# A change to a kernel

A Trainium2 kernel in raw Bass. Each change is traced through the code before it is run; then its result is given, and at the end why.

## The inputs

From the reference program:

~~~python
kernel_name = 'mk_adj_preln_d2_adj_r2_321b0d'
_drawn_inputs = setup_inputs
def setup_inputs(seed: int=0):
    np.random.seed(seed)
    _w = jnp.asarray
    def _rec_inputs():
        import jax
        import jax.numpy as jnp
        _gk = jax.random.key(seed)
        x = -0.0002928 + 1 * jax.random.normal(jax.random.fold_in(_gk, 1), (8, 1024, 128), jnp.float32)
        _a = jax.random.bernoulli(jax.random.fold_in(_gk, 2), 0.015625, (8, 1024, 1024))
        adj = _a.astype(jnp.int32)
        return (x, adj)
    x, adj = _rec_inputs()
    def _L0_gnn_setup():
        import jax, jax.numpy as jnp
        import numpy as np
        IN_F = 128
        OUT_F = 128
        ALPHA = 0.2
        def _xavier(key, shape, gain=1.414):
            fan_in, fan_out = (shape[0], shape[1])
            limit = gain * np.sqrt(6.0 / (fan_in + fan_out))
            return jax.random.uniform(key, shape, jnp.float32, -limit, limit)
        key = jax.random.key(seed)
        k1, k2, k3, k4 = jax.random.split(key, 4)
        B, N = (8, 1024)
        h = jax.random.normal(k1, (B, N, IN_F), jnp.float32)
        adj = jax.random.randint(k2, (B, N, N), 0, 2, jnp.int32)
        W = _xavier(k3, (IN_F, OUT_F))
        a = _xavier(k4, (2 * OUT_F, 1))
        return {'h': h, 'adj': adj, 'W': W, 'a': a}
    _L0_gnn_all = _L0_gnn_setup()
    _L0_gnn_in = {k: v for k, v in _L0_gnn_all.items() if k in ('W', 'a')}
    del _L0_gnn_all
    def _L1_gnn_setup():
        import jax, jax.numpy as jnp
        import numpy as np
        NEG_INF = -1000000000.0
        LEAKY_SLOPE = 0.2
        key = jax.random.key(seed)
        k1, k2, k3, k4 = jax.random.split(key, 4)
        B, N, D_in, D_out = (8, 1024, 128, 128)
        x = jax.random.normal(k1, (B, N, D_in), dtype=jnp.float32)
        adj_matrix = jax.random.randint(k2, (B, N, N), 0, 2, dtype=jnp.int32)
        W = jax.random.normal(k3, (D_out, D_in), dtype=jnp.float32) / np.sqrt(D_in)
        a = jax.random.normal(k4, (1, 2 * D_out), dtype=jnp.float32) / np.sqrt(2 * D_out)
        return {'x': x, 'adj_matrix': adj_matrix, 'W': W, 'a': a}
    _L1_gnn_all = _L1_gnn_setup()
    _L1_gnn_in = {k: v for k, v in _L1_gnn_all.items() if k in ('W', 'a')}
    del _L1_gnn_all
    return {'x': x, 'adj': adj, 'L0_gnn_W': _L0_gnn_in['W'], 'L0_gnn_a': _L0_gnn_in['a'], 'L1_gnn_W': _L1_gnn_in['W'], 'L1_gnn_a': _L1_gnn_in['a']}
def setup_inputs(seed=0):
    import zlib
    import numpy as np
    out = dict(_drawn_inputs(seed))
    spreads = {}
    factors = {}
    for name, (base, spread) in spreads.items():
        noise = np.random.default_rng([zlib.crc32(name.encode()), seed]).standard_normal(out[name].shape)
        drawn = base * np.exp(spread * noise) if base else spread * noise
        out[name] = jnp.asarray(drawn.astype(out[name].dtype))
    for name, factor in factors.items():
        out[name] = (out[name] * factor).astype(out[name].dtype)
    return out
~~~

## The kernel

This version passes the check below. Parts that the changes do not touch are left out, as marked.

~~~python
from contextlib import ExitStack
import concourse.bass as bass
from concourse import mybir
P = 128
F32 = mybir.dt.float32
I32 = mybir.dt.int32
ALU = mybir.AluOpType
ACT = mybir.ActivationFunctionType
AX_X = mybir.AxisListType.X
SLOPE = 0.2
EPS = 1e-5
EMPTY = 2.0 ** -112
Q_SCALE = 2.0 ** 80
def gat_two_layers(nc, x, adj, w0, w0t, a0, w1, w1t, a1, r_rows, out):
    B, T, _, N = adj.shape
    D = x.shape[2]
    C = D + 1
    E = D + 2
    BANK = 512
    NB = 3
    LAST = 2 * B - 1
# ... lines 22 to 29 stand in the diff
    xv = x.rearrange("b (p t) d -> b p (t d)", t=T)
    ov = out.rearrange("b (p t) d -> b p (t d)", t=T)
    with ExitStack() as ctx:
        def sb(name, shape, dt=F32):
            return ctx.enter_context(nc.sbuf_tensor(name, shape, dt))
        def ps(name, shape):
            return ctx.enter_context(nc.psum_tensor(name, shape, F32))
        def sem(name):
            return ctx.enter_context(nc.semaphore(name))
        ident = sb("ident", [P, P])
        neg_half = sb("neg_half", [P, T])
        gate = sb("gate", [P, 1])
        rT = sb("rT", [T, P])
        act_gate = sb("act_gate", [P, 1])
        w_ext = sb("w_ext", [P, 2, E])
        w_tr = sb("w_tr", [P, 2, D])
        a_cols = sb("a_cols", [P, 2, 2])
        adj_sb = sb("adj_sb", [P, SLOTS * T * N], I32)
        x0 = sb("x0", [P, SLOTS * T * D])
        x1 = sb("x1", [P, SLOTS * T * D])
        stats = sb("stats", [P, T, 6])
        mean2 = sb("mean2", [P, T])
        mdiff = sb("mdiff", [P, T])
        m2sum = sb("m2sum", [P, T])
        negmean = sb("negmean", [P, T])
        shift = sb("shift", [P, T])
# ... lines 56 to 61 stand in the diff
        wh = sb("wh", [P, 2, T, C])
        ecol = sb("ecol", [P, T, 2])
        emax = sb("emax", [P, 1])
        cmax = sb("cmax", [P, 1])
        zrow = sb("zrow", [P, T])
        args = sb("args", [P, 3, T])
        sqr = sb("sqr", [P, 2, 3, T])
        row_r = sb("row_r", [P, 2, N])
        uniform = sb("uniform", [P, 2, C])
        pbuf = sb("pbuf", [P, T, N])
        accs = sb("accs", [P, T, C])
        rec = sb("rec", [P, T])
        hp = sb("hp", [P, T, D])
        ex = sb("ex", [P, T * D])
# ... lines 76 to 86 stand in the diff
        adj_in = [sem(f"adj_in{t}") for t in range(T)]
        const_set = sem("const_set")
        wa_done = sem("wa_done")
        wext_ready = sem("wext_ready")
        bn_done = sem("bn_done")
        halves_done = sem("halves_done")
        mean_ready = sem("mean_ready")
        vareps_ready = sem("vareps_ready")
        rstd_ready = sem("rstd_ready")
        shift_ready = sem("shift_ready")
        xn_ready = sem("xn_ready")
        tr_done = sem("tr_done")
        hT_ready = sem("hT_ready")
        prj_done = sem("prj_done")
        e_copied = sem("e_copied")
        wh_ready = sem("wh_ready")
        emax_ready = sem("emax_ready")
# ... lines 104 to 108 left out
        q_ready = sem("q_ready")
        r_spread = sem("r_spread")
        row0_ready = sem("row0_ready")
# ... lines 112 to 115 left out
        p_ready = sem("p_ready")
# ... lines 117 to 125 left out
        x1_ready = sem("x1_ready")
        out_stored = sem("out_stored")
        def wait_x(eng, b):
            if isinstance(b, int) and b < SLOTS:
                if b == 0:
                    eng.wait_ge(x_half, 16)
                eng.wait_ge(x_first[b], 16)
# ... lines 133 to 139 stand in the diff
            return x_at(buf, b).rearrange("p (t d) -> p t d", t=T)
        def adj_at(b, t):
            return adj_sb[:, bass.ds((b % SLOTS) * (T * N) + t * N, N)]
        def schedule(eng, stage, setup, last):
            def pair(b):
                stage(2 * b + 3, 1, 1, b, (0, b + 2), 0, (1, b + 1))
                stage(2 * b + 4, 0, 0, b + 3, (1, b), 1, (0, b + 4))
# ... lines 147 to 159 left out
        def first(n):
            return isinstance(n, int) and n == 0
        def stage_of_layer1(b):
            return LAST - 1 if isinstance(b, int) and b == B - 2 else 2 * b + 3
        def norm_is_late(n):
            return isinstance(n, int) and n in NORM_LATE
        block = ctx.enter_context(nc.Block())
        @block.sync
        def _(sp):
            def load_adj(b, t):
                sp.dma_start(adj_at(b, t), adj[b, t]).then_inc(adj_in[t], 16)
            def later_x(b):
                sp.wait_ge(x1_ready, b - SLOTS + 1)
                if not isinstance(b, int) or b > SLOTS:
                    sp.wait_ge(x_in, 16 * (b - SLOTS))
                sp.dma_start(x_at(x0, b), xv[b]).then_inc(x_in, 16)
            def next_adj(b, tiles):
                for t in tiles:
                    sp.wait_ge(adj_in[t], 16 * b)
                    load_adj(b, t)
            def later_adj(b, tiles):
                for t in tiles:
                    sp.wait_ge(p_ready, T * (2 * b + 3) + t + 1)
                    load_adj(b + SLOTS, t)
            def write_r(m):
                sp.wait_ge(rT_ready, m)
                sp.dma_start(r_rows, rT[:, :]).then_inc(r_written, 16)
            def spread_row(m, g):
                sp.wait_ge(r_written, 16 * m)
                sp.dma_start(row_r[:, g, :],
                             r_rows.rearrange("t p -> (t p)").partition_broadcast(P)
                             ).then_inc(row_in, 16)
            def load_row(m, g):
                write_r(m)
                spread_row(m, g)
# ... lines 195 to 210 stand in the diff
            next_adj(1, [4])
            spread_row(1, 1)
            next_adj(1, range(5, T))
            next_adj(2, range(5))
            load_row(2, 0)
            next_adj(2, range(5, T))
            later_x(3)
# ... lines 218 to 228 left out
            with sp.Fori(0, B - 5) as b:
# ... lines 230 to 236 left out
            for k in range(NB):
                sp.wait_ge(last_ready, k + 1)
                lo, hi = k * NB * D, (k * NB + tiles_in[k]) * D
                sp.dma_start(ov[B - 1][:, lo:hi],
                             x_at(x1, B - 1)[:, lo:hi]).then_inc(out_stored, 16)
            sp.wait_ge(out_stored, 16 * (B - 1 + NB))
        @block.gpsimd
# ... lines 244 to 258 stand in the diff
                nc.gpsimd.affine_select(out=ident[:, :], in_=ident[:, :],
                                        compare_op=ALU.not_equal, fill=1.0, base=0,
                                        pattern=[[-1, P]], channel_multiplier=1).then_inc(const_set, 1)
# ... lines 262 to 286 stand in the diff
                                     accum_out=hsum[:, :]).then_inc(hT_ready, 1)
            def exps(m, g):
                act.wait_ge(args_ready, m + 1)
                nc.scalar.activation(sqr[:, g, :, :], args[:, :, :], ACT.Exp).then_inc(sqr_ready, 1)
# ... lines 291 to 304 stand in the diff
                    act.wait_ge(r_turned, m)
                    nc.scalar.activation(rT[:, :], tp[0:T, 0:P], ACT.Copy).then_inc(rT_ready, 1)
            def scale_accs(e):
                if not (isinstance(e, int) and e == 0):
                    act.wait_ge(hp_free, e)
                act.wait_ge(rec_ready, e + 1)
                for t in range(T):
                    op = nc.scalar.activation(hp[:, t, :], accs[:, t, 0:D], ACT.Copy,
                                              scale=rec[:, t:t + 1])
                op.then_inc(hp_ready, 1)
            def elu_exp(e, b):
                act.wait_ge(hp_ready, e + 1)
                nc.scalar.activation(ex[:, :], hp[:, :, :].rearrange("p t d -> p (t d)"),
                                     ACT.Exp).then_inc(ex_ready, 1)
                act.wait_ge(ex_ready, b + 1)
                nc.scalar.activation(ex[:, :], ex[:, :], ACT.Relu, bias=1.0,
# ... lines 321 to 342 stand in the diff
                        elu_exp(n - 1, epi[1])
# ... lines 344 to 385 stand in the diff
                dve.wait_ge(prj_done, m + 1)
                full = prj[:, 0:2, 0:NB * E].rearrange("p b (s e) -> p b s e", e=E)[:, :, :, D:E]
                nc.vector.tensor_copy(ecol[:, 0:2 * NB, :].rearrange("p (b s) e -> p b s e", b=2),
                                      full).then_inc(e_copied, 1)
                part = prj[:, 2, 0:tiles_in[2] * E].rearrange("p (s e) -> p s e", e=E)[:, :, D:E]
                nc.vector.tensor_copy(ecol[:, 2 * NB:T, :], part).then_inc(e_copied, 1)
                nc.vector.tensor_scalar(uniform[:, g, 0:D], USUM, EMPTY, None,
# ... lines 393 to 398 stand in the diff
                dve.wait_ge(cmax_ready, m + 1)
                nc.vector.tensor_scalar(zrow[:, :], ecol[:, :, 0], cmax[:, 0:1], 0.0, ALU.add,
                                        ALU.max).then_inc(z_ready, 1)
                nc.vector.tensor_scalar(args[:, 0, :], ecol[:, :, 1], cmax[:, 0:1], 1.0 - SLOPE,
                                        ALU.subtract, ALU.mult)
                nc.vector.tensor_scalar(args[:, 1, :], ecol[:, :, 1], cmax[:, 0:1], SLOPE,
                                        ALU.subtract, ALU.mult)
                dve.wait_ge(z_ready, m + 1)
                nc.vector.tensor_scalar(args[:, 2, :], zrow[:, :], SLOPE - 1.0, None,
                                        ALU.mult).then_inc(args_ready, 1)
            def mask(n, g, l, b, t):
                if l == 0:
# ... lines 411 to 424 stand in the diff
                if k == 0 and not (isinstance(e, int) and e == 0):
                    dve.wait_ge(hp_ready, e)
                dve.wait_ge(acc_done, NB * e + k + 1)
                w = tiles_in[k]
                nc.vector.tensor_tensor(
                    accs[:, k * NB:k * NB + w, :],
                    acc[:, k, 0:w * C].rearrange("p (s c) -> p s c", c=C),
                    uniform[:, g, :].unsqueeze(1).to_broadcast([P, w, C]),
                    ALU.add).then_inc(acc_copied, 1)
            def take_acc(e, g):
                for k in range(NB):
                    copy_acc(e, g, k)
                dve.wait_ge(acc_copied, NB * e + NB)
                nc.vector.reciprocal(rec[:, :], accs[:, :, D]).then_inc(rec_ready, 1)
            def add_hp(e, l, b):
                hp_row = hp[:, :, :].rearrange("p t d -> p (t d)")
                if l == 0:
                    dve.wait_ge(elu_ready, b + 1)
                    if not isinstance(b, int) or b >= SLOTS:
                        dve.wait_ge(out_stored, 16 * (b - SLOTS + 1))
                    nc.vector.scalar_tensor_tensor(x_at(x1, b), hp_row, 0.0, ex[:, :], ALU.max,
                                                   ALU.subtract).then_inc(hp_free, 1)
                else:
                    dve.wait_ge(hp_ready, e + 1)
                    nc.vector.tensor_tensor(x_at(x1, b), hp_row, x_at(x1, b),
                                            ALU.add).then_inc(hp_free, 1)
            def add_x0(e, l, b):
                if l == 0:
                    dve.wait_ge(hp_free, e + 1)
# ... lines 454 to 483 stand in the diff
                        mask(n, g, l, b, t)
                def residual(*parts):
                    if epi is not None:
                        for part in parts:
                            part(n - 1, *epi)
                def layernorm():
                    if norm is not None:
                        statistics(n + 2, *norm)
                        moments(n + 2)
                def prep_e():
                    if prep is not None:
                        copy_e(n + 1, 1 - g)
                def prep_args():
# ... lines 497 to 507 stand in the diff
                    take_acc(n - 1, 1 - g)
                    masks(2, 3, 4)
                    residual(add_hp)
                    masks(5, 6, 7)
                    return
                masks(*range(TAKE_AFTER + 1))
                take_acc(n - 1, 1 - g)
                prep_e()
                masks(4)
                prep_args()
                if norm_is_late(n):
                    residual(add_hp, add_x0)
                    layernorm()
                    masks(5, 6, 7)
                else:
                    layernorm()
                    masks(5)
                    residual(add_hp)
                    masks(6)
                    residual(add_x0)
                    masks(7)
            def last():
                x = x3_at(x1, B - 1)
                for k, w in enumerate(tiles_in):
                    lo = k * NB
                    copy_acc(LAST, 1, k)
                    dve.wait_ge(acc_copied, NB * LAST + k + 1)
                    nc.vector.reciprocal(rec[:, lo:lo + w], accs[:, lo:lo + w, D]).then_inc(rec_ready, 1)
                    dve.wait_ge(rec_ready, LAST + k + 1)
                    for t in range(lo, lo + w):
                        op = nc.vector.scalar_tensor_tensor(x[:, t, :], accs[:, t, 0:D],
                                                            rec[:, t:t + 1], x[:, t, :],
                                                            ALU.mult, ALU.add)
                    op.then_inc(last_ready, 1)
# ... lines 542 to 566 stand in the diff
                                     skip_group_check=True)
                nc.tensor.matmul(USUM, hsum[:, 0:1].to_broadcast([P, P]), w_ext[:, l, 0:D],
                                 start=False, stop=True, skip_group_check=True).then_inc(prj_done, 1)
            def spread_emax(m):
                pe.wait_ge(emax_ready, m + 1)
                nc.tensor.transpose(tp[:, 0:P], emax[:, 0:1].to_broadcast([P, P]),
                                    ident[:, :]).then_inc(emax_spread, 1)
            def spread_r(g):
                pe.wait_ge(sqr_ready, 1)
                for t in range(T):
                    mm = nc.tensor.transpose(tp[:, t * P:(t + 1) * P],
                                             sqr[:, g, 2, t:t + 1].to_broadcast([P, P]), ident[:, :])
                    if t % 4 == 3:
                        mm.then_inc(r_spread, 1)
            def turn_r(m, g):
                pe.wait_ge(sqr_ready, m + 1)
                nc.tensor.transpose(tp[0:T, 0:P], sqr[:, g, 2, :],
                                    ident[:, :]).then_inc(r_turned, 1)
            def keep_warm(count):
# ... lines 586 to 592 stand in the diff
                    pe.wait_ge(p_half, 1)
                else:
                    pe.wait_ge(p_ready, T * n + t + 1)
                for i, (k, s) in enumerate(bank_of):
                    if halved and i == T // 2:
                        pe.wait_ge(p_ready, 1)
                    if t == 0 and s == 0 and not (isinstance(n, int) and n == 0):
                        pe.wait_ge(acc_copied, NB * (n - 1) + k + 1)
                    mm = nc.tensor.matmul(acc[:, k, s * C:(s + 1) * C],
                                          pbuf[:, t, i * P:(i + 1) * P], wh[:, g, t, :],
                                          start=(t == 0 and s == 0), stop=(t == T - 1),
                                          skip_group_check=True)
                    if t == T - 1 and s == tiles_in[k] - 1:
                        mm.then_inc(acc_done, 1)
                if t == TAKE_AFTER:
                    mm.then_inc(p_used, 1)
            def attend_last(n, g):
                pe.wait_ge(wh_ready, T * n + T)
                for k, w in enumerate(tiles_in):
                    for t in range(LAST_SPLIT, T):
                        if k == 0:
                            pe.wait_ge(p_ready, T * n + t + 1)
                        for s in range(w):
                            i = k * NB + s
                            mm = nc.tensor.matmul(acc[:, k, s * C:(s + 1) * C],
                                                  pbuf[:, t, i * P:(i + 1) * P], wh[:, g, t, :],
                                                  start=False, stop=(t == T - 1),
                                                  skip_group_check=True)
                    mm.then_inc(acc_done, 1)
            def setup():
                pe.wait_ge(const_set, 4)
                keep_warm(WARM[0])
                pe.wait_ge(w_in, 96)
                for l in range(2):
                    mm = nc.tensor.matmul(prj[:, 0, 2 * l:2 * l + 2], w_tr[:, l, :], a_cols[:, l, :],
# ... lines 628 to 654 stand in the diff
                    tiles(*range(LAST_SPLIT))
                    attend_last(n, g)
                else:
                    project(n + 1, prep)
                    tiles(0)
                    spread_emax(n + 1)
                    tiles(1, 2)
                    turn_r(n + 1, 1 - g)
                    tiles(3, 4, 5, 6)
                    if norm is not None:
                        transposes(n + 2)
                    tiles(7)
            schedule(pe, stage, setup, lambda: None)
def kernel(x, adj, L0_gnn_W, L0_gnn_a, L1_gnn_W, L1_gnn_a):
# ... lines 669 to 675 left out
    w0, w1 = np.asarray(L0_gnn_W), np.asarray(L1_gnn_W)
    ins = {
        "x": x, "adj": adj,
        "w0": w0, "w0t": w0.T, "a0": np.asarray(L0_gnn_a).reshape(2, d).T,
        "w1": w1.T, "w1t": w1, "a1": np.asarray(L1_gnn_a).reshape(2, d).T,
# ... lines 681 to 693 left out
~~~

## The check

Each version is built for the chip and then run in the instruction-level simulator with its race detector on. The run must end, and the outputs must be finite and agree with the reference within bounds. A version can fail by a data race, a semaphore race, a deadlock, NaN or inf, wrong values, a read of memory that it has not written, or a refusal by the build. The simulator fills memory that was never written with NaN and refuses most reads of bytes that still belong to an earlier tile. The race detector takes semaphore waits and drains, with what follows from them, as order. Queue order serves between TensorE's matmuls and transposes, except in the row-tile case below; on another engine it does not order a compute instruction's write after an earlier compute instruction's read, whatever the distance. It also counts as data races, when nothing orders them, two engines on one PSUM bank and 32-partition quadrant, reads included; two matmuls from different row tiles of one tiling mode into one bank and quadrant; and two Pool instructions in which different Q7 cores both read or both write the same 16 partitions, the cores being counted from each operand's start partition. A wait on an engine's compute instruction covers its earlier compute instructions. Most reads of SBUF or PSUM bytes last written under another tensor's name are refused, padding included.

## Change 1, to the kernel above

~~~diff
--- before.py
+++ after.py
@@ -22,8 +22,8 @@
     SLOTS = 3
     TAKE_AFTER = 3
     LAST_SPLIT = T // 2
-    DVE_SHARE = 5
-    WARM = (24, 10, 8, 8, 10)
+    HALF = T // 2
+    WARM = (24, 6, 4, 3)
     NORM_LATE = (1, LAST - 2)
     bank_of = [(i // NB, i % NB) for i in range(T)]
     tiles_in = [NB, NB, T - 2 * NB]
@@ -56,6 +56,8 @@
         between = sb("between", [P, T])
         vareps = sb("vareps", [P, T])
         rstd = sb("rstd", [P, T])
+        rstd0 = sb("rstd0", [P, T])
+        q_rstd = sb("q_rstd", [P, T])
         xn = sb("xn", [P, T, D])
         hT = sb("hT", [P, T * P])
         hsum = sb("hsum", [P, 1])
@@ -76,11 +78,23 @@
         acc = ps("acc", [P, NB, BANK])
         prj = ps("prj", [P, NB, BANK])
         tp = ps("tp", [P, 2 * BANK])
+        HSUM0 = acc[:, NB - 1, 0:1]
         USUM = prj[:, NB - 1, tiles_in[-1] * E:tiles_in[-1] * E + D]
         w_in = sem("w_in")
         x_half = sem("x_half")
+        bn_half = sem("bn_half")
+        mean0_sum = sem("mean0_sum")
+        mean0_ready = sem("mean0_ready")
+        pool_halves = sem("pool_halves")
+        pool_means = sem("pool_means")
+        rstd0_ready = sem("rstd0_ready")
         xn_dve = sem("xn_dve")
-        row0_dve = sem("row0_dve")
+        tr_half = sem("tr_half")
+        hT_dve = sem("hT_dve")
+        hsum_done = sem("hsum_done")
+        hsum_ready = sem("hsum_ready")
+        usum_done = sem("usum_done")
+        q_rstd_ready = sem("q_rstd_ready")
         p_half = sem("p_half")
         x_first = [sem(f"x_first{b}") for b in range(SLOTS)]
         x_in = sem("x_in")
@@ -133,7 +147,7 @@
             else:
                 eng.wait_ge(x_in, 16 * (b - SLOTS + 1))
         def xn_before(m):
-            return T * m - DVE_SHARE
+            return T * m - HALF
         def x_at(buf, b):
             return buf[:, bass.ds((b % SLOTS) * (T * D), T * D)]
         def x3_at(buf, b):
@@ -195,16 +209,15 @@
             def store(b):
                 sp.wait_ge(hp_free, stage_of_layer1(b) + 1)
                 sp.dma_start(ov[b], x_at(x1, b)).then_inc(out_stored, 16)
-            half = T * D // 2
-            sp.dma_start(x0[:, 0:half], xv[0][:, 0:half]).then_inc(x_half, 16)
-            sp.dma_start(x0[:, half:2 * half], xv[0][:, half:2 * half]).then_inc(x_first[0], 16)
+            sp.dma_start(x0[:, 0:HALF * D], xv[0][:, 0:HALF * D]).then_inc(x_half, 16)
+            sp.dma_start(w_tr[:, 0, :], w0t).then_inc(w_in, 16)
+            sp.dma_start(a_cols[:, 0, :], a0).then_inc(w_in, 16)
+            sp.dma_start(w_ext[:, 0, 0:D], w0).then_inc(w_in, 16)
             sp.dma_start(x_at(x0, 1), xv[1]).then_inc(x_first[1], 16)
-            for l, (w, wt, a) in enumerate(((w0, w0t, a0), (w1, w1t, a1))):
-                sp.dma_start(w_tr[:, l, :], wt).then_inc(w_in, 16)
-                sp.dma_start(a_cols[:, l, :], a).then_inc(w_in, 16)
-                sp.dma_start(w_ext[:, l, 0:D], w).then_inc(w_in, 16)
+            for t in range(HALF):
+                load_adj(0, t)
             sp.dma_start(x_at(x0, 2), xv[2]).then_inc(x_first[2], 16)
-            for t in range(T):
+            for t in range(HALF, T):
                 load_adj(0, t)
             next_adj(1, range(4))
             write_r(1)
@@ -244,15 +257,36 @@
         def _(pool):
             def normaliser(m):
                 pool.wait_ge(vareps_ready, m + 1)
-                if not isinstance(m, int) or m > 0:
+                if not isinstance(m, int) or m > 1:
                     pool.wait_ge(xn_ready, xn_before(m))
-                if isinstance(m, int) and m == 1:
-                    pool.wait_ge(xn_dve, DVE_SHARE)
                 nc.gpsimd.tensor_tensor(rstd[:, :], vareps[:, :], neg_half[:, :],
                                         ALU.pow).then_inc(rstd_ready, 1)
-                pool.wait_ge(rstd_ready, m + 1)
+                pool.wait_ge(rstd_ready, m)
                 nc.gpsimd.tensor_tensor(shift[:, :], negmean[:, :], rstd[:, :],
                                         ALU.mult).then_inc(shift_ready, 1)
+            def variance(m):
+                pool.wait_ge(bn_done, m + 1)
+                nc.gpsimd.tensor_tensor(mdiff[:, :], stats[:, :, 1], stats[:, :, 4],
+                                        ALU.subtract).then_inc(pool_halves, 1)
+                nc.gpsimd.tensor_tensor(m2sum[:, :], stats[:, :, 2], stats[:, :, 5],
+                                        ALU.add).then_inc(pool_halves, 1)
+                pool.wait_ge(pool_halves, 3 * m + 2)
+                nc.gpsimd.tensor_tensor(between[:, :], mdiff[:, :], mdiff[:, :],
+                                        ALU.mult).then_inc(pool_means, 1)
+                nc.gpsimd.tensor_scalar(m2sum[:, :], m2sum[:, :], D * EPS, 1.0 / D, ALU.add,
+                                        ALU.mult).then_inc(pool_means, 1)
+                pool.wait_ge(pool_means, 4 * m + 2)
+                nc.gpsimd.tensor_scalar(between[:, :], between[:, :], 0.25, None,
+                                        ALU.mult).then_inc(pool_means, 1)
+                pool.wait_ge(pool_means, 4 * m + 3)
+                nc.gpsimd.tensor_tensor(vareps[:, :], m2sum[:, :], between[:, :],
+                                        ALU.add).then_inc(vareps_ready, 1)
+            def centre(m):
+                nc.gpsimd.tensor_tensor(mean2[:, :], stats[:, :, 1], stats[:, :, 4],
+                                        ALU.add).then_inc(pool_halves, 1)
+                pool.wait_ge(pool_halves, 3 * m)
+                nc.gpsimd.tensor_scalar(negmean[:, :], mean2[:, :], -0.5, None,
+                                        ALU.mult).then_inc(pool_means, 1)
             def setup():
                 nc.gpsimd.memset(ident[:, :], 0.0).then_inc(const_set, 1)
                 pool.wait_ge(const_set, 1)
@@ -262,25 +296,45 @@
                 nc.gpsimd.memset(neg_half[:, :], -0.5).then_inc(const_set, 1)
                 nc.gpsimd.memset(uniform[:, :, D:C], EMPTY * N).then_inc(const_set, 1)
                 pool.wait_ge(const_set, 4)
-                normaliser(0)
+                variance(0)
+                pool.wait_ge(vareps_ready, 1)
+                nc.gpsimd.tensor_tensor(rstd0[:, :], vareps[:, :], neg_half[:, :],
+                                        ALU.pow).then_inc(rstd0_ready, 1)
+                pool.wait_ge(rstd0_ready, 1)
+                pool.wait_ge(xn_ready, HALF)
+                pool.wait_ge(xn_dve, HALF)
+                pool.wait_ge(bn_done, 2)
+                centre(1)
+                variance(1)
                 normaliser(1)
-                normaliser(2)
             def stage(n, g, l, b, epi, prep, norm):
-                if norm is not None and not first(n):
+                if norm is not None:
                     normaliser(n + 2)
             schedule(pool, stage, setup, lambda: None)
         @block.scalar
         def _(act):
             def normalise(m, l, b):
-                if not isinstance(m, int) or m > 0:
-                    act.wait_ge(tr_done, m)
-                act.wait_ge(shift_ready, m + 1)
+                act.wait_ge(tr_done, m)
+                act.wait_ge(shift_ready, m)
                 nc.scalar.activation(act_gate[:, :], shift[:, 0:1], ACT.Copy)
                 src = x3_at(x1 if l else x0, b)
-                for t in range(DVE_SHARE if isinstance(m, int) and m == 0 else 0, T):
+                for t in range(T):
                     nc.scalar.activation(xn[:, t, :], src[:, t, :], ACT.Identity,
                                          bias=shift[:, t:t + 1],
                                          scale=rstd[:, t:t + 1]).then_inc(xn_ready, 1)
+            def centre_first():
+                act.wait_ge(mean0_ready, 1)
+                src = x3_at(x0, 0)
+                for t in range(HALF):
+                    nc.scalar.activation(xn[:, t, :], src[:, t, :], ACT.Relu,
+                                         bias=negmean[:, t:t + 1]).then_inc(xn_ready, 1)
+            def copy_hT_first():
+                act.wait_ge(tr_half, 1)
+                nc.scalar.activation(hT[:, 0:HALF * P], tp[:, 0:HALF * P],
+                                     ACT.Copy).then_inc(hT_ready, 1)
+            def copy_hsum_first():
+                act.wait_ge(hsum_done, 1)
+                nc.scalar.activation(hsum[:, :], HSUM0, ACT.Copy).then_inc(hsum_ready, 1)
             def copy_hT(m):
                 act.wait_ge(tr_done, m + 1)
                 nc.scalar.activation(hT[:, :], tp[:, :], ACT.Relu,
@@ -291,14 +345,24 @@
                 act.wait_ge(sqr_ready, m + 1)
                 nc.scalar.mul(wh[:, g, :, D], sqr[:, g, 1, :], Q_SCALE).then_inc(q_ready, 1)
             def scale_wh(m, g, tiles):
-                act.wait_ge(q_ready, m + 1)
+                first_batch = isinstance(m, int) and m == 0
+                if first_batch:
+                    act.wait_ge(q_rstd_ready, 1)
+                    if tiles[-1] >= 2 * NB:
+                        act.wait_ge(e_copied, 3)
+                else:
+                    act.wait_ge(q_ready, m + 1)
                 for t in tiles:
                     k, s = bank_of[t]
+                    scale = q_rstd[:, t:t + 1] if first_batch else wh[:, g, t, D:C]
                     nc.scalar.activation(wh[:, g, t, 0:D], prj[:, k, s * E:s * E + D], ACT.Copy,
-                                         scale=wh[:, g, t, D:C]).then_inc(wh_ready, 1)
+                                         scale=scale).then_inc(wh_ready, 1)
             def copy_r(m, g):
                 if isinstance(m, int) and m == 0:
-                    act.wait_ge(r_spread, 1)
+                    act.wait_ge(r_spread, 2)
+                    nc.scalar.activation(row_r[:, g, N // 2:N], tp[:, N // 2:N],
+                                         ACT.Copy).then_inc(row0_ready, 1)
+                    act.wait_ge(p_half, 1)
                     nc.scalar.activation(row_r[:, g, 0:N // 2], tp[:, 0:N // 2],
                                          ACT.Copy).then_inc(row0_ready, 1)
                 else:
@@ -321,22 +385,34 @@
                                      scale=-1.0).then_inc(elu_ready, 1)
             def rows(m, g):
                 exps(m, g)
-                if isinstance(m, int) and m == 0:
-                    scale_wh(m, g, range(2))
-                    copy_r(m, g)
-                    scale_wh(m, g, range(2, T))
-                else:
-                    scale_wh(m, g, range(4))
-                    copy_r(m, g)
-                    scale_wh(m, g, range(4, T))
+                scale_wh(m, g, range(4))
+                copy_r(m, g)
+                scale_wh(m, g, range(4, T))
             def setup():
-                normalise(0, 0, 0)
-                copy_hT(0)
+                half = slice(HALF * D, T * D)
+                nc.scalar.dma_start(x0[:, half], xv[0][:, half]).then_inc(x_first[0], 16)
+                nc.scalar.dma_start(w_tr[:, 1, :], w1t).then_inc(w_in, 16)
+                nc.scalar.dma_start(a_cols[:, 1, :], a1).then_inc(w_in, 16)
+                nc.scalar.dma_start(w_ext[:, 1, 0:D], w1).then_inc(w_in, 16)
+                centre_first()
+                copy_hT_first()
+                exps(0, 0)
+                copy_hsum_first()
+                scale_wh(0, 0, range(1))
+                copy_r(0, 0)
+                scale_wh(0, 0, range(1, 3))
                 normalise(1, 0, 1)
-                rows(0, 0)
+                scale_wh(0, 0, range(3, T - 1))
                 copy_hT(1)
-                normalise(2, 0, 2)
+                scale_wh(0, 0, range(T - 1, T))
             def stage(n, g, l, b, epi, prep, norm):
+                if first(n):
+                    exps(1, 1 - g)
+                    copy_r(1, 1 - g)
+                    normalise(2, *norm)
+                    scale_wh(1, 1 - g, range(T))
+                    copy_hT(2)
+                    return
                 if epi is not None:
                     scale_accs(n - 1)
                     if epi[0] == 0:
@@ -344,42 +420,63 @@
                 if prep is not None:
                     rows(n + 1, 1 - g)
                 if norm is not None:
-                    if not first(n):
-                        normalise(n + 2, *norm)
+                    normalise(n + 2, *norm)
                     copy_hT(n + 2)
             schedule(act, stage, setup, lambda: None)
         @block.vector
         def _(dve):
+            def means_first(lo, hi, k):
+                dve.wait_ge(bn_half, 1) if k == 0 else dve.wait_ge(bn_done, 1)
+                nc.vector.tensor_tensor(mean2[:, lo:hi], stats[:, lo:hi, 1], stats[:, lo:hi, 4],
+                                        ALU.add).then_inc(mean0_sum, 1)
+                dve.wait_ge(mean0_sum, k + 1)
+                nc.vector.tensor_scalar(negmean[:, lo:hi], mean2[:, lo:hi], -0.5, None,
+                                        ALU.mult).then_inc(mean0_ready, 1)
+            def statistics_first():
+                src = x3_at(x0, 0)
+                dve.wait_ge(x_half, 16)
+                nc.vector.memset(gate[:, :], 0.0)
+                for t in range(HALF):
+                    st = nc.vector.bn_stats(stats[:, t, :], src[:, t, :])
+                st.then_inc(bn_half, 1)
+                means_first(0, HALF, 0)
+                dve.wait_ge(x_first[0], 16)
+                nc.vector.memset(gate[:, :], 0.0)
+                for t in range(HALF, T):
+                    st = nc.vector.bn_stats(stats[:, t, :], src[:, t, :])
+                st.then_inc(bn_done, 1)
+                means_first(HALF, T, 1)
+                dve.wait_ge(mean0_ready, 2)
+                for t in range(HALF, T):
+                    nc.vector.tensor_scalar(xn[:, t, :], src[:, t, :], negmean[:, t:t + 1], 0.0,
+                                            ALU.add, ALU.max).then_inc(xn_dve, 1)
             def statistics(m, l, b):
                 if l:
                     dve.wait_ge(x1_ready, b + 1)
-                elif isinstance(b, int) and b == 0:
-                    dve.wait_ge(x_half, 16)
                 else:
                     wait_x(dve, b)
+                if isinstance(m, int) and m <= 2:
+                    dve.wait_ge(vareps_ready, m)
                 nc.vector.memset(gate[:, :], 0.0)
                 src = x3_at(x1 if l else x0, b)
                 for t in range(T):
-                    if l == 0 and isinstance(b, int) and b == 0 and t == T // 2:
-                        dve.wait_ge(x_first[0], 16)
                     st = nc.vector.bn_stats(stats[:, t, :], src[:, t, :])
                 st.then_inc(bn_done, 1)
             def moments(m):
                 dve.wait_ge(bn_done, m + 1)
-                if not isinstance(m, int) or m > 0:
-                    dve.wait_ge(shift_ready, m)
+                dve.wait_ge(shift_ready, m - 1)
                 nc.vector.tensor_tensor(mdiff[:, :], stats[:, :, 1], stats[:, :, 4],
                                         ALU.subtract).then_inc(halves_done, 1)
                 nc.vector.scalar_tensor_tensor(m2sum[:, :], stats[:, :, 2], D * EPS, stats[:, :, 5],
                                                ALU.add, ALU.add).then_inc(halves_done, 1)
                 nc.vector.tensor_tensor(mean2[:, :], stats[:, :, 1], stats[:, :, 4],
                                         ALU.add).then_inc(halves_done, 1)
-                dve.wait_ge(halves_done, 3 * m + 3)
+                dve.wait_ge(halves_done, 3 * m - 3)
                 nc.vector.scalar_tensor_tensor(between[:, :], mdiff[:, :], 0.25, mdiff[:, :],
                                                ALU.mult, ALU.mult).then_inc(mean_ready, 1)
                 nc.vector.tensor_scalar(negmean[:, :], mean2[:, :], -0.5, None,
                                         ALU.mult).then_inc(mean_ready, 1)
-                dve.wait_ge(mean_ready, 2 * m + 2)
+                dve.wait_ge(mean_ready, 2 * m - 2)
                 nc.vector.scalar_tensor_tensor(vareps[:, :], m2sum[:, :], 1.0 / D, between[:, :],
                                                ALU.mult, ALU.add).then_inc(vareps_ready, 1)
             def copy_e(m, g):
@@ -393,6 +490,23 @@
                                         ALU.mult).then_inc(e_copied, 1)
                 dve.wait_ge(e_copied, 3 * m + 3)
                 nc.vector.tensor_reduce(emax[:, :], ecol[:, :, 1], AX_X, ALU.max).then_inc(emax_ready, 1)
+            def copy_e_first():
+                dve.wait_ge(prj_done, 1)
+                dve.wait_ge(rstd0_ready, 1)
+                for lo, hi, k0, k1 in ((0, 2 * NB, 0, 2), (2 * NB, T, 2, NB)):
+                    w = (hi - lo) // (k1 - k0)
+                    raw = prj[:, k0:k1, 0:w * E].rearrange("p b (s e) -> p b s e", e=E)[:, :, :, D:E]
+                    by = rstd0[:, lo:hi].rearrange("p (b s) -> p b s", b=k1 - k0)
+                    nc.vector.tensor_tensor(
+                        ecol[:, lo:hi, :].rearrange("p (b s) e -> p b s e", b=k1 - k0), raw,
+                        by.unsqueeze(3).to_broadcast([P, k1 - k0, w, 2]),
+                        ALU.mult).then_inc(e_copied, 1)
+                dve.wait_ge(e_copied, 2)
+                nc.vector.tensor_reduce(emax[:, :], ecol[:, :, 1], AX_X, ALU.max).then_inc(emax_ready, 1)
+            def uniform_first():
+                dve.wait_ge(usum_done, 1)
+                nc.vector.tensor_scalar(uniform[:, 0, 0:D], USUM, EMPTY, None,
+                                        ALU.mult).then_inc(e_copied, 1)
             def exp_args(m):
                 dve.wait_ge(emax_spread, m + 1)
                 nc.vector.tensor_reduce(cmax[:, :], tp[:, 0:P], AX_X, ALU.max).then_inc(cmax_ready, 1)
@@ -411,14 +525,17 @@
                     dve.wait_ge(adj_in[t], 16 * (b + 1))
                 if not first(n) and t == 0:
                     dve.wait_ge(p_used, n)
-                if t == 0:
+                if first(n):
+                    dve.wait_ge(row0_ready, 2)
+                elif t == 0:
                     dve.wait_ge(row_in, 16 * n)
                 nc.vector.scalar_tensor_tensor(pbuf[:, t, :], row_r[:, g, :],
                                                sqr[:, g, 0, t:t + 1], adj_at(b, t),
                                                ALU.max, ALU.min).then_inc(p_ready, 1)
             def mask_part(g, b, t, cols):
                 dve.wait_ge(adj_in[t], 16)
-                return nc.vector.scalar_tensor_tensor(pbuf[:, t, cols], row_r[:, g, cols],
+                row = tp[:, cols] if cols.start == 0 else row_r[:, g, cols]
+                return nc.vector.scalar_tensor_tensor(pbuf[:, t, cols], row,
                                                       sqr[:, g, 0, t:t + 1],
                                                       adj_at(b, t)[:, cols], ALU.max, ALU.min)
             def copy_acc(e, g, k):
@@ -454,30 +571,25 @@
                     nc.vector.tensor_tensor(x_at(x1, b), x_at(x1, b), x_at(x0, b),
                                             ALU.add).then_inc(x1_ready, 1)
             def setup():
-                statistics(0, 0, 0)
-                moments(0)
-                statistics(1, 0, 1)
+                statistics_first()
                 dve.wait_ge(wa_done, 1)
                 nc.vector.tensor_copy(w_ext[:, :, D:E],
                                       prj[:, 0, 0:4].rearrange("p (l e) -> p l e", l=2)
                                       ).then_inc(wext_ready, 1)
-                dve.wait_ge(shift_ready, 1)
-                for t in range(DVE_SHARE):
-                    nc.vector.tensor_scalar(xn[:, t, :], x3_at(x0, 0)[:, t, :], rstd[:, t:t + 1],
-                                            shift[:, t:t + 1], ALU.mult,
-                                            ALU.add).then_inc(xn_dve, 1)
-                moments(1)
-                statistics(2, 0, 2)
-                moments(2)
-                copy_e(0, 0)
+                dve.wait_ge(tr_done, 1)
+                nc.vector.tensor_copy(hT[:, HALF * P:T * P],
+                                      tp[:, HALF * P:T * P]).then_inc(hT_dve, 1)
+                statistics(1, 0, 1)
+                copy_e_first()
                 exp_args(0)
-                dve.wait_ge(r_spread, 2)
-                nc.vector.tensor_copy(row_r[:, 0, N // 2:N],
-                                      tp[:, N // 2:N]).then_inc(row0_dve, 1)
+                dve.wait_ge(q_ready, 1)
+                nc.vector.tensor_tensor(q_rstd[:, :], wh[:, 0, :, D], rstd0[:, :],
+                                        ALU.mult).then_inc(q_rstd_ready, 1)
+                dve.wait_ge(r_spread, 1)
+                mask_part(0, 0, 0, slice(0, N // 2)).then_inc(p_half, 1)
                 dve.wait_ge(row0_ready, 1)
-                mask_part(0, 0, 0, slice(0, N // 2)).then_inc(p_half, 1)
-                dve.wait_ge(row0_dve, 1)
                 mask_part(0, 0, 0, slice(N // 2, N)).then_inc(p_ready, 1)
+                uniform_first()
             def stage(n, g, l, b, epi, prep, norm):
                 def masks(*tiles):
                     for t in tiles:
@@ -497,11 +609,13 @@
                     if prep is not None:
                         exp_args(n + 1)
                 if first(n):
-                    masks(1, 2)
+                    masks(1, 2, 3)
+                    layernorm()
+                    masks(4)
                     prep_e()
-                    masks(3)
+                    masks(5)
                     prep_args()
-                    masks(4, 5, 6, 7)
+                    masks(6, 7)
                     return
                 if isinstance(n, int) and n == LAST:
                     masks(0, 1)
@@ -542,25 +656,55 @@
             schedule(dve, stage, setup, last)
         @block.tensor
         def _(pe):
+            def turn(t):
+                return nc.tensor.transpose(tp[:, t * P:(t + 1) * P], xn[:, t, :], ident[:, :])
+            def transposes_first():
+                for t in range(HALF):
+                    pe.wait_ge(xn_ready, t + 1)
+                    mm = turn(t)
+                mm.then_inc(tr_half, 1)
+                keep_warm(WARM[2])
+                for t in range(HALF, T):
+                    pe.wait_ge(xn_dve, t - HALF + 1)
+                    mm = turn(t)
+                mm.then_inc(tr_done, 1)
             def transposes(m):
                 if isinstance(m, int) and m == 1:
-                    pe.wait_ge(row0_dve, 1)
-                    pe.wait_ge(row0_ready, 1)
-                elif not isinstance(m, int) or m > 1:
+                    pe.wait_ge(p_ready, 1)
+                    pe.wait_ge(row0_ready, 2)
+                else:
                     pe.wait_ge(rT_ready, m - 1)
-                if not (isinstance(m, int) and m == 0):
-                    pe.wait_ge(xn_ready, xn_before(m + 1))
-                for t in [*range(DVE_SHARE, T), *range(DVE_SHARE)]:
-                    if isinstance(m, int) and m == 0 and t < DVE_SHARE:
-                        pe.wait_ge(xn_dve, t + 1)
-                    elif isinstance(m, int) and m == 0:
-                        pe.wait_ge(xn_ready, t - DVE_SHARE + 1)
-                    mm = nc.tensor.transpose(tp[:, t * P:(t + 1) * P], xn[:, t, :], ident[:, :])
+                pe.wait_ge(xn_ready, xn_before(m + 1))
+                for t in range(T):
+                    mm = turn(t)
                 mm.then_inc(tr_done, 1)
+            def project_first():
+                pe.wait_ge(wext_ready, 1)
+                pe.wait_ge(hT_ready, 1)
+                for t, (k, s) in enumerate(bank_of):
+                    if t == HALF:
+                        pe.wait_ge(hT_dve, 1)
+                    mm = nc.tensor.matmul(prj[:, k, s * E:(s + 1) * E], hT[:, t * P:(t + 1) * P],
+                                          w_ext[:, 0, :], start=(s == 0), stop=True,
+                                          skip_group_check=True)
+                mm.then_inc(prj_done, 1)
+            def hsum_first(tiles):
+                pe.wait_ge(rstd0_ready, 1)
+                for t in tiles:
+                    mm = nc.tensor.matmul(HSUM0, xn[:, t, :], rstd0[:, t:t + 1], start=(t == 0),
+                                          stop=True, skip_group_check=True)
+                if tiles[-1] == T - 1:
+                    mm.then_inc(hsum_done, 1)
+            def usum_first():
+                pe.wait_ge(hsum_ready, 1)
+                nc.tensor.matmul(USUM, hsum[:, 0:1].to_broadcast([P, P]), w_ext[:, 0, 0:D],
+                                 start=False, stop=True,
+                                 skip_group_check=True).then_inc(usum_done, 1)
             def project(m, l):
                 pe.wait_ge(hT_ready, m + 1)
-                if not isinstance(m, int) or m > 0:
-                    pe.wait_ge(wh_ready, T * m)
+                pe.wait_ge(wh_ready, T * m)
+                if isinstance(m, int) and m == 1:
+                    pe.wait_ge(e_copied, 3)
                 for t, (k, s) in enumerate(bank_of):
                     nc.tensor.matmul(prj[:, k, s * E:(s + 1) * E], hT[:, t * P:(t + 1) * P],
                                      w_ext[:, l, :], start=(s == 0), stop=True,
@@ -586,7 +730,9 @@
                 for _ in range(count):
                     nc.tensor.transpose(acc[:, 0, 0:P], ident[:, :], ident[:, :])
             def attend(n, g, t):
-                if t % 4 == 0:
+                if first(n):
+                    pe.wait_ge(wh_ready, t + 1)
+                elif t % 4 == 0:
                     pe.wait_ge(wh_ready, T * n + t + 4)
                 halved = first(n) and t == 0
                 if halved:
@@ -628,27 +774,28 @@
                                           start=(l == 0), stop=True, skip_group_check=True)
                 mm.then_inc(wa_done, 1)
                 keep_warm(WARM[1])
-                transposes(0)
-                keep_warm(WARM[2])
-                pe.wait_ge(wext_ready, 1)
-                project(0, 0)
+                transposes_first()
+                project_first()
+                hsum_first(range(HALF))
+                spread_emax(0)
+                hsum_first(range(HALF, T))
                 keep_warm(WARM[3])
-                spread_emax(0)
-                keep_warm(WARM[4])
                 spread_r(0)
-                transposes(1)
+                usum_first()
             def stage(n, g, l, b, epi, prep, norm):
                 def tiles(*ts):
                     for t in ts:
                         attend(n, g, t)
                 if first(n):
-                    tiles(0)
+                    tiles(0, 1)
+                    transposes(1)
+                    tiles(2)
                     project(1, prep)
-                    tiles(1)
+                    tiles(3)
                     spread_emax(1)
-                    tiles(2)
+                    tiles(4)
                     turn_r(1, 1)
-                    tiles(3, 4, 5, 6)
+                    tiles(5, 6)
                     transposes(2)
                     tiles(7)
                 elif isinstance(n, int) and n == LAST:
~~~

### Trace

1. Hunks in order (T=8, D=128, E=130, C=129, HALF=4).
- Constants: `HALF` replaces `DVE_SHARE`; `WARM` has four entries.
- New SBUF `rstd0`, `q_rstd`; `HSUM0` is `acc` bank 2, column 0; new semaphores; `row0_dve` is removed.
- `xn_before(m)` = 8m−4.
- SP loads are reordered; layer-1 weights and the second half of x0 move to the ACT queue.
- Pool: new `variance`, `centre`; `normaliser` counts shift by one; setup does `variance(0)`, `rstd0`, `centre(1)`, `variance(1)`, `normaliser(1)`.
- ACT: `centre_first`, `copy_hT_first`, `copy_hsum_first`; `scale_wh` uses `q_rstd`; `copy_r`, setup and stage 0 are reordered.
- DVE: `statistics_first`, `copy_e_first`, `uniform_first`; `moments` counts; `mask_part` reads `tp`; setup and stage 0 are reordered.
- PE: `transposes_first`, `project_first`, `hsum_first`, `usum_first`; new waits; stage 0 is reordered.

2. Pool counts. `variance(0)` adds 2 to `pool_halves`, waits 2, adds 3 to `pool_means`, waits 2 then 3. `centre(1)` takes `pool_halves` to 3, waits 3·1=3, and takes `pool_means` to 4. `variance(1)` takes `pool_halves` to 5 and waits 5, takes `pool_means` to 6 and waits 6, then 7 and waits 7. All are reachable. `rstd_ready` and `shift_ready` now start at m=1, so the waits for m, and for m−1 in `moments`, match. `moments(2)` is the first call: `halves_done` 3·2−3=3, `mean_ready` 2. These agree.

3. Is `stats` overwritten under Pool's reads? `statistics(1)` waits `vareps_ready` ≥1 and `statistics(2)` waits ≥2. That increment is the last instruction of `variance`, so it covers the earlier reads. `centre(1)` writes `mean2` and `negmean` after `xn_ready` ≥4, `xn_dve` ≥4 and `bn_done` ≥2, which cover both readers of `negmean`. `variance(1)` rewrites `mdiff` and `between` after the `rstd0_ready` wait. `moments(2)` waits `shift_ready` ≥1. Closed.

4. x0 halves. ACT's `centre_first` reads tiles 0–3 after `mean0_ready` ≥1, which follows DVE's `x_half` wait. DVE reads tiles 4–7 after `x_first[0]`. `w_in` gets three DMAs from SP and three from ACT, 96 in all, and PE waits for the full 96.

5. `xn` reuse. `normalise(1)` waits `tr_done` ≥1 only, but `hsum_first` also reads `xn` on PE. ACT runs `copy_hsum_first` earlier, with `hsum_done` on the t=7 matmul. The Trainium skill, "TensorE: Matmul & The Clock Gate", states that matmuls end in program order, so all eight are covered. `xn_ready` is 4 after setup, 12 after m=1 = `xn_before(2)`, and 20 after m=2. The transposes' waits match.

6. `tp` in setup. The Trainium skill, "PSUM — Partial Sum Buffer", warns that two engines on one bank and quadrant collide, reads included. Bank 0 holds columns 0–511 and bank 1 holds 512–1023.
- ACT copies bank 0 after `tr_half` while PE transposes into bank 1. DVE copies bank 1 after `tr_done`.
- `spread_emax(0)` writes bank 0 after PE's `hT_ready` wait.
- `spread_r(0)` waits `sqr_ready`, which follows `exp_args`' read through `args_ready`, and PE has waited `hT_dve`.
- DVE's `mask_part` reads bank 0 after `r_spread` ≥1. ACT reads bank 1 after ≥2 and bank 0 only after `p_half`.
- `transposes(1)` waits `p_ready` ≥1 and `row0_ready` ≥2.
`mask_part` has one PSUM tensor input, which is legal.

7. `tp` in stage 0. `project(1)` waits `hT_ready` ≥2, that is `copy_hT(1)`, before `spread_emax(1)`. `turn_r(1)` waits `sqr_ready` ≥2. `transposes(2)` waits `rT_ready` ≥1. No overlap is left.

8. `acc` bank 2. `hsum_first` t=0 has `start=True`. Between its halves only `spread_emax` runs, in another bank; the warm transposes go to bank 0 afterwards. ACT reads `HSUM0`, and PE waits `hsum_ready` in `usum_first` before any `attend`. The first `attend` matmul in bank 2 (t=0, s=0) has `start=True`, so the leftover column is overwritten.

9. `prj` banks. DVE copies the `wa` columns, and `project_first` waits `wext_ready`. `copy_e_first` reads banks 0–1, then bank 2. ACT's `scale_wh(0,..)` waits `q_rstd_ready`, which comes after those reads. `usum_first` writes bank 2, columns 260–387. Its `hsum_ready` wait follows `exps(0,0)`, so DVE's bank 2 read is finished. The bits there were cleared by tile 6's `start=True` and columns 0–259 alone were set, so it overwrites. Can ACT read bank 2 meanwhile? `range(1)` and `range(1,3)` use bank 0. `range(3,7)` ends in 6 ≥ 6 and waits `e_copied` ≥3, which is `uniform_first`, after `usum_done`. `project(1)` waits `wh_ready` ≥8 and `e_copied` ≥3. `copy_e(1)` brings the count to 6 = 3m+3.

10. Deadlock trace, setup.
- DVE order: `statistics(1)` needs `vareps_ready` 1; Pool's `variance(0)` needs only `bn_done` 1.
- `exp_args(0)` needs `emax_spread`; PE needs `rstd0_ready` and `emax_ready`, both supplied.
- ACT `scale_wh(range(1))` needs `q_rstd_ready`; DVE needs `q_ready`, incremented in `exps(0,0)`.
- `copy_r(0)` needs `p_half`; DVE needs `r_spread` 1 and `adj_in[0]`.
- `normalise(1)` needs Pool's `shift_ready` 1, which needs `bn_done` 2, already given.
- `copy_hT(1)` needs `transposes(1)`, after `tiles(0,1)`. Those need `wh_ready` 2 and `p_ready` 2, and mask 1 needs `row0_ready` 2. All come earlier.
- `project(1)` needs tile 7's scale, which follows `copy_hT(1)`. It is reached.

11. Deadlock trace, stage 0. DVE runs masks 1–3, `layernorm` m=2, mask 4, then `prep_e`, which needs `prj_done` 2; PE's tile 2 needs `p_ready` 3. `prep_args` needs `spread_emax(1)`, after tile 3. `turn_r(1)` needs `exps(1)`, which needs `prep_args`; tile 4 needs `p_ready` 5. `normalise(2)` needs `tr_done` 2 and `shift_ready` 2; Pool needs `vareps_ready` 3 and `xn_ready` 12. `transposes(2)` needs `xn_ready` 20. No cycle appears. The lines of `schedule` that give stage 0's `norm` are left out.

12. Same-engine and cross-engine reuse.
- `normalise(2)` waits `tr_done` 2.
- `copy_hT(1)` overwrites `hT` and `hsum` after `tr_done` 2, which covers `project_first` and `usum_first`; ACT's `hsum` write is ordered through `hsum_ready`.
- `copy_hT(2)` follows `tr_done` 3, after `project(1)`.
- `copy_e(1)` rewrites `ecol` after `prj_done` 2, which follows `wh_ready` 8 and the `exp_args(0)` chain.
- `mask_part` reads `sqr` after `q_ready`.
- `scale_wh(1)` waits `q_ready` 2, which follows `copy_e(1)`'s `prj` reads through `args_ready`.
- The second `gate` memset follows the wait on `mean0_sum` ≥1, which covers the first.

13. Values. relu(rstd·(x−μ)) = rstd·relu(x−μ), since rstd>0. So `ecol` = raw·`rstd0`, `wh` = raw·q·`rstd0`, and the denominator column stays q. Token partitions of `prj` match `rstd0[:, t]`. `HSUM0` = Σ `xn`ᵀ·`rstd0` gives per-feature sums, the layout `copy_hT` yields. The Pool variance is (M2a+M2b+D·EPS)/D + 0.25·mdiff², the same as `moments`. `rstd0` and `q_rstd` are written before every read.

14. Weighing. No unordered access, count mismatch or cycle was found. The riskiest new access is `prj` bank 2, shared by `usum_first`, `uniform_first` and `scale_wh`, and `act.wait_ge(e_copied, 3)` closes it. The forecast is a pass.

Verdict before the run: it passes the check (chance of passing: 72 in 100).

### Result

The version passed the check. It also gave the right result on a Trainium2 chip.

## Why change 1 passed

A near version failed with a data race:

~~~text
PsumBankConflict: PSUM bank conflict (core 0): DVE READ(prj) and the earlier PE WRITE(prj) both use PSUM bank 5, partitions 0-31, and nothing orders them: the earlier instruction is PE instruction #56 and engine DVE is only synchronized with PE instructions through #52.
Prior Instruction I-2208 :  PE Matmult out=[dt.float32@prj_set+1412:[[1536, 128], [1, 1]]] in=[dt.float32@rstd0_set+3:[[8, 128], [1, 1]], dt.float32@xn_set+384:[[1024, 128], [1, 128]]] start_tensor_calc=False stop_tensor_calc=True tile_size=(128, 128) tile_position=(0, 0) 
[cut]
~~~

From that version to this one (the hunks that bear on the fault; 4 others are left out):

~~~diff
--- before.py
+++ after.py
@@ -79,5 +79,5 @@
         prj = ps("prj", [P, NB, BANK])
         tp = ps("tp", [P, 2 * BANK])
-        HSUM0 = prj[:, NB - 1, tiles_in[-1] * E + D:tiles_in[-1] * E + D + 1]
+        HSUM0 = acc[:, NB - 1, 0:1]
         USUM = prj[:, NB - 1, tiles_in[-1] * E:tiles_in[-1] * E + D]
         w_in = sem("w_in")
@@ -688,5 +692,5 @@
                 pe.wait_ge(rstd0_ready, 1)
                 for t in tiles:
-                    mm = nc.tensor.matmul(HSUM0, xn[:, t, :], rstd0[:, t:t + 1], start=False,
+                    mm = nc.tensor.matmul(HSUM0, xn[:, t, :], rstd0[:, t:t + 1], start=(t == 0),
                                           stop=True, skip_group_check=True)
                 if tiles[-1] == T - 1:
~~~

The weak point is PSUM bank sharing in the new setup, where `hsum_first` writes on PE while DVE's `copy_e_first` reads `prj`. The rule comes from the Trainium skill, "PSUM — Partial Sum Buffer": two engines on one bank and quadrant collide even at disjoint columns. The message applies the same rule.

The near version placed `HSUM0` in `prj[:, NB - 1, ...]`, column 2·130+128 = 388. The message's PE write, `prj_set+1412`, is 2·512+388, with `rstd0` and `xn` as inputs: a `hsum_first` matmul, its `xn` offset 384 being tile 3. `acc` takes three banks, so the third bank of `prj` is bank 5. Tile 3 is PE instruction #56, so #52, the last one that DVE is synchronized with, is the `prj_done` matmul just before tile 0. The DVE read of that bank behind such a wait is the third-bank `tensor_tensor` of `copy_e_first`. It waits on `prj_done` ≥1 and `rstd0_ready` ≥1, and `hsum_first(range(HALF))` is issued after the `prj_done` matmul, so nothing covers it.

`HSUM0 = acc[:, NB - 1, 0:1]` removes the overlap. The hunks shown do not touch `copy_e_first`; its read is safe because no PE write into `prj` follows until `usum_first`, whose `hsum_ready` wait comes after that read. In the new bank, ACT reads after `hsum_done`, and PE waits `hsum_ready` before any `attend`. No earlier matmul has cleared that bank's bits, so `start=(t == 0)` is needed there; the version without it was not run. The chip run also gave the right result.

The trace in hindsight. Step 8 decided it: it took `HSUM0` as part of `acc` bank 2, which keeps it away from DVE's `prj` reads, and checked `start=True` and the `hsum_ready` wait; step 5 had named `hsum_done`. Step 9 then found `prj` bank 2 free of unordered PE writes. Step 14 ranked the right bank as riskiest but named `act.wait_ge(e_copied, 3)` as the closing line; the near run's message points to the placement of `HSUM0` instead, and that wait alone was not run. One detail of step 5 is false: `xn_ready` is 4 after `centre_first`, not after setup, because ACT's setup also runs `normalise(1, 0, 1)` and ends at 12; the waits it compared still match. Step 11 rested on the left-out `schedule` lines for stage 0's `norm`; the pass settles that no cycle arises.

To carry over. When a change gives a new matmul output a spare column of an existing PSUM tensor, list every other engine's access to that whole bank and check that a wait orders each against the new matmul. If the output moves to another bank, check again which matmul clears that bank's bits.
